# A change to a kernel

A Trainium2 kernel in raw Bass. Each change is traced through the code before it is run; then its result is given, and at the end why.

## The inputs

The reference program's inputs, by name, type and shape:

~~~text
x: float32 [16, 112, 256]
ctx_1024: float32 [16, 375, 256]
mask_Bx1xSxS2_ff1: float32 [16, 1, 112, 375]
g_xattn: float32 [2]
g_ffn: float32 [2]
L0_xattn_Wq: float32 [256, 1024]
L0_xattn_Wk: float32 [256, 1024]
L0_xattn_Wv: float32 [256, 1024]
L0_xattn_Wo: float32 [1024, 256]
L0_xattn_bo: float32 [256]
L0_ffn_w_gate: float32 [768, 256]
L0_ffn_w_up: float32 [768, 256]
L0_ffn_w_down: float32 [256, 768]
L1_xattn_wq_w: float32 [256, 256]
L1_xattn_wq_b: float32 [256]
L1_xattn_wk_w: float32 [256, 256]
L1_xattn_wk_b: float32 [256]
L1_xattn_wv_w: float32 [256, 256]
L1_xattn_wv_b: float32 [256]
L1_xattn_wo_w: float32 [256, 256]
L1_xattn_wo_b: float32 [256]
L1_ffn_norm_weight: float32 [256]
L1_ffn_router_w: float32 [8, 256]
L1_ffn_sw1: float32 [256, 1024]
L1_ffn_sb1: float32 [1024]
L1_ffn_sw2: float32 [1024, 256]
L1_ffn_sb2: float32 [256]
L1_ffn_ew1: float32 [8, 256, 1024]
L1_ffn_eb1: float32 [8, 1024]
L1_ffn_ew2: float32 [8, 1024, 256]
L1_ffn_eb2: float32 [8, 256]
~~~

## The kernel

This version passes the check below. Parts that the changes do not touch are left out, as marked.

~~~python
import concourse.bass as bass
from concourse import mybir
from contextlib import ExitStack
F32 = mybir.dt.float32
F16 = mybir.dt.float16
U32 = mybir.dt.uint32
I32 = mybir.dt.int32
ALU = mybir.AluOpType
ACT = mybir.ActivationFunctionType
AX = mybir.AxisListType
B, S, D, NC = 16, 112, 256, 375
T = B * S
KD = D // 128
NKV, KV = 3, 125
# ... lines 15 to 21 left out
HC1 = FF1 // 128
E = 8
MAXT = (2 * T + E * 127) // 128
ROW = D + 1 + E
W1N, W2N = KD * FF1, HC1 * D
# ... lines 27 to 32 left out
GW = TG * S
NP = H // 2
WS = 32.0
# ... lines 36 to 38 left out
def wait(eng, sem, n):
    if not (isinstance(n, int) and n <= 0):
        eng.wait_ge(sem, n)
# ... lines 42 to 49 left out
    def sb(name, shape, dt=F32):
        return ctx.enter_context(nc.sbuf_tensor(name, shape, dt))
# ... lines 52 to 64 left out
        sb, ps, sem = make_allocators(nc, ctx)
# ... lines 66 to 80 left out
def norm_phase(nc, tag, x_res, ident32, xh, xl, n_out=None, rms_w=None, quant=None, weights=((), 0), start=None,
               quantiser=None):
    with ExitStack() as ctx:
        sb, ps, sem = make_allocators(nc, ctx)
# ... lines 85 to 109 left out
        def _(sp):
# ... lines 111 to 114 left out
            for i, (src, hi, lo) in enumerate(loads):
                wait(sp, w_lo, i - (SB - 1))
# ... lines 117 to 119 left out
        def _(dve):
# ... lines 121 to 174 left out
            if quantiser is not None:
                quantiser.low(dve)
# ... lines 177 to 188 left out
        def _(act):
            def split(i):
# ... lines 191 to 193 left out
                nc.scalar.activation(st, st, ACT.Copy, scale=WS).then_inc(scaled, 1)
                act.wait_ge(scaled, i + 1)
                nc.scalar.activation(hi, st, ACT.Copy).then_inc(w_hi, 1)
# ... lines 197 to 210 left out
            for j in range(NG * KD):
                g, k = j // KD, j % KD
                act.wait_ge(transposed, j + 1)
                nc.scalar.activation(xh[:, k, g * GW:(g + 1) * GW], tp[:, j % 4, 0:GW],
                                     ACT.Copy).then_inc(hi_done, 1)
            if quantiser is not None:
                quantiser.high(act)
# ... lines 218 to 239 left out
def attention0_phase(nc, A, x_res, xh, xl, ident32, tanh_g, ctx16, start):
    SC = float(DH0) ** -0.5 / (WS * WS)
    PW = 384
    with ExitStack() as ctx:
        sb, ps, sem = make_allocators(nc, ctx)
# ... lines 245 to 301 left out
        def _(sp):
            sp.dma_start(ctx32[:], A["ctxT"][:, :, 0:NC].rearrange("k p n -> p k n")).then_inc(ctx_in, 16)
            sp.dma_start(bo[:], A["L0_xattn_bo"].partition_broadcast(S)).then_inc(bo_in, 16)
            for b in range(B):
# ... lines 306 to 309 left out
                wait(sp, ctx_kept, 16 * b)
# ... lines 311 to 313 left out
        def _(pe):
# ... lines 315 to 342 left out
            def job(name, b):
                i = NUMBER[name, b]
                wait(pe, job_lo, i - 1)
# ... lines 346 to 354 left out
            def scores(g):
                b, p = divmod(g, NP)
                pe.wait_ge(job_lo, max(NUMBER[f"K{p}", b], NUMBER[f"Q{p // 4}", b]) + 1)
                wait(pe, exp_done, 2 * g)
                c = b % 2
                for n, (q, k) in enumerate(((qh, kh), (qh, kl), (ql, kh))):
                    for i in range(2):
                        r = slice(64 * i, 64 * i + 64)
                        mm = nc.tensor.matmul(ps_s[:, i, 0:NC], q[r, c, p, :], k[r, c, p, :],
                                              start=(n == 0), stop=(n == 2))
                        if n == 2:
                            mm.then_inc(scored, 1)
            def transposes(g):
                for i in range(2):
                    pe.wait_ge(exp_done, 2 * g + i + 1)
                    wait(pe, pt_lo, 2 * (g - 1) + i + 1)
                    for t in range(NKV):
                        mm = nc.tensor.transpose(ps_t[:, i, t * S:(t + 1) * S],
                                                 p32[:, g % 2, i, t * KV:t * KV + 128], ident32[0:S, 0:S])
                    mm.then_inc(p_transposed, 1)
            def weighted_values(g):
                b, p = divmod(g, NP)
                for i in range(2):
                    h = 2 * p + i
                    pe.wait_ge(pt_lo, 2 * g + i + 1)
                    if h == 0:
                        pe.wait_ge(job_lo, NUMBER["V02", b] + 1)
                        wait(pe, o_ready, 2 * b - 1)
                    if h == 8:
                        pe.wait_ge(job_lo, NUMBER["V12", b] + 1)
                        wait(pe, o_ready, 2 * b)
# ... lines 386 to 406 left out
        def _(act):
            def high(name, b):
                i = NUMBER[name, b]
                bank, c = i % 2, b % 2
                act.wait_ge(job_done, i + 1)
                if name[0] == "V":
                    h, t = int(name[1]), int(name[2])
                    last = nc.scalar.activation(vh[:, t, h * 512:(h + 1) * 512], ps_j[0:KV, bank, :], ACT.Copy)
                elif name[0] == "K":
                    last = nc.scalar.activation(kh[:, c, int(name[1]), :], ps_j[:, bank, 0:NC], ACT.Copy)
                elif name[0] == "Q":
                    p = 4 * int(name[1])
                    last = nc.scalar.activation(qh[:, c, p:p + 4, 0:S], ps_j[:, bank, 0:4 * S].rearrange(
                        "p (h s) -> p h s", h=4), ACT.Copy)
                else:
                    k = 4 * int(name[2])
                    last = nc.scalar.activation(flat(oth[:, k:k + 4, :]), ps_j[:, bank, 0:4 * S], ACT.Copy)
                last.then_inc(job_hi, 1)
            def exponentials(g):
                for i in range(2):
                    act.wait_ge(max_ready, 2 * g + i + 1)
                    h = 2 * (g % NP) + i
                    nc.scalar.activation(p32[:, g % 2, i, 0:NC], ps_s[0:S, i, 0:NC], ACT.Exp,
                                         bias=nb[:, g % 2, i:i + 1], scale=SC,
                                         accum_out=rsum[:, h:h + 1]).then_inc(exp_done, 1)
            def transposed_high(g):
                for i in range(2):
                    act.wait_ge(p_transposed, 2 * g + i + 1)
                    wait(act, pv_done, 2 * (g - 2) + i + 1)
                    nc.scalar.activation(pt[:, g % 2, i, 0, :, 0:S], ps_t[0:KV, i, 0:NKV * S].rearrange(
                        "p (t s) -> p t s", t=NKV), ACT.Copy).then_inc(pt_hi, 1)
            act.wait_ge(ctx_in, 16)
            nc.scalar.activation(cx[:, 0, 0, :, :], ctx32[:], ACT.Copy).then_inc(ctx_hi, 1)
            act.wait_ge(zeroed, 4)
            for name, b in FIRST:
                high(name, b)
            for g in range(SLOTS):
# ... lines 444 to 446 left out
                for name, b in js[:1]:
                    high(name, b)
                if g < G:
                    exponentials(g)
                for name, b in js[1:]:
                    high(name, b)
# ... lines 453 to 470 left out
        def _(dve):
            link = Chain(dve, chain)
            def low(name, b):
                i = NUMBER[name, b]
                bank, c = i % 2, b % 2
                if name == "W":
                    dve.wait_ge(job_done, i + 1)
                    nc.vector.scalar_tensor_tensor(out=x_res[:, b, :], in0=ps_j[0:S, bank, 0:D], scalar=gate[:],
                                                   in1=x_res[:, b, :], op0=ALU.mult, op1=ALU.add).then_inc(job_lo, 1)
                    return
                dve.wait_ge(job_hi, HI_NUMBER[name, b] + 1)
                if name[0] == "V":
                    h, t = int(name[1]), int(name[2])
                    hc = slice(h * 512, (h + 1) * 512)
                    last = nc.vector.tensor_tensor(vl[:, t, hc], ps_j[0:KV, bank, :], vh[:, t, hc], ALU.subtract)
                elif name[0] == "K":
                    p = int(name[1])
                    last = nc.vector.tensor_tensor(kl[:, c, p, :], ps_j[:, bank, 0:NC], kh[:, c, p, :], ALU.subtract)
                elif name[0] == "Q":
                    p = 4 * int(name[1])
                    last = nc.vector.tensor_tensor(
                        ql[:, c, p:p + 4, 0:S], ps_j[:, bank, 0:4 * S].rearrange("p (h s) -> p h s", h=4),
                        qh[:, c, p:p + 4, 0:S], ALU.subtract)
                else:
                    k = 4 * int(name[2])
                    last = nc.vector.tensor_tensor(flat(otl[:, k:k + 4, :]), ps_j[:, bank, 0:4 * S],
                                                   flat(oth[:, k:k + 4, :]), ALU.subtract)
                last.then_inc(job_lo, 1)
            def maxima(g):
                for i in range(2):
                    dve.wait_ge(scored, 2 * g + i + 1)
                    wait(dve, max_ready, 2 * (g - 1) + i + 1)
# ... lines 503 to 509 left out
            def normalise(g):
                b, half = g // NP, (g % NP) // 4
                hh = slice(8 * half, 8 * half + 8)
                dve.wait_ge(exp_done, 2 * g + 2)
                link(nc.vector.reciprocal(rinv[:, hh], rsum[:, hh]))
                dve.wait_ge(pv_done, 2 * g + 2)
                nc.vector.tensor_tensor(
                    on[:, 512 * half:512 * half + 512].rearrange("p (h d) -> p h d", h=8),
                    ps_o[0:S, half, :].rearrange("p (h d) -> p h d", h=8),
                    rinv[:, hh].unsqueeze(2).to_broadcast([S, 8, DH0]), ALU.mult).then_inc(o_ready, 1)
# ... lines 520 to 523 left out
            link(nc.vector.tensor_scalar(gate[:], tanh_g[0:S, 0:1], 1.0 / (WS * WS), None, ALU.mult))
            dve.wait_ge(zeroed, 4)
            for name, b in FIRST:
                low(name, b)
            dve.wait_ge(bo_added, B)
            for g in range(SLOTS):
# ... lines 530 to 532 left out
                for name, b in js[:1]:
                    low(name, b)
# ... lines 535 to 538 left out
                for name, b in js[1:]:
                    low(name, b)
def feed_forward0_phase(nc, A, x_res, xh, xl, ident32, tanh_g):
    with ExitStack() as ctx:
        sb, ps, sem = make_allocators(nc, ctx)
# ... lines 544 to 558 left out
        names = ("job_done", "copied", "reduced", "mx_part", "mx_all", "chain", "scal", "g_rounded", "g_int",
                 "sig_done", "u_rounded", "t_done", "g2_rounded", "w_done", "o_rounded", "o_split", "down_done",
                 "x_done", "sig_raw", "g2_int", "o_hi")
        (job_done, copied, reduced, mx_part, mx_all, chain, scal, g_rounded, g_int, sig_done, u_rounded, t_done,
         g2_rounded, w_done, o_rounded, o_split, down_done, x_done,
         sig_raw, g2_int, o_hi) = (sem(f"f0_{n}") for n in names)
        NJ = 2 * OC0
        KU = 1.0 / WS
        block = ctx.enter_context(nc.Block())
        @block.tensor
        def _(pe):
            def group(g):
                for j in range(NJ):
                    w, o = (wup, wgt)[j // OC0], j % OC0
                    wait(pe, copied, g * NJ + (j - 5))
                    mm = products(nc, pj[:, j % 6, 0:GW], [
                        (w[:, 0, k, o * 128:(o + 1) * 128], w[:, 1, k, o * 128:(o + 1) * 128],
                         xh[:, k, bass.ds(g * GW, GW)], xl[:, k, bass.ds(g * GW, GW)]) for k in range(KD)])
                    mm.then_inc(job_done, 1)
# ... lines 578 to 580 left out
            for t in range(B):
# ... lines 582 to 586 left out
                mm = products(nc, po[0:S, t % 2, 0:D], [
                    (oh[:, g, o, i * S:(i + 1) * S], ol[:, g, o, i * S:(i + 1) * S],
                     wdn[:, 0, o, :], wdn[:, 1, o, :]) for o in range(OC0)])
                mm.then_inc(down_done, 1)
        def gate_sigmoid(act, o):
# ... lines 592 to 594 left out
            nc.scalar.activation(sg_t[:, o % 2, :], G[:, o, :], ACT.Sigmoid, scale=sc[:, 3:4]).then_inc(sig_raw, 1)
            act.wait_ge(sig_raw, o + 1)
            nc.scalar.activation(sg_t[:, o % 2, :], sg_t[:, o % 2, :], ACT.Identity, bias=m_c[:], scale=UQ
                                 ).then_inc(sig_done, 1)
        @block.scalar
        def _(act):
            with act.Fori(0, NG) as g:
                for j in range(NJ):
                    dst, o = (U, G)[j // OC0], j % OC0
                    act.wait_ge(job_done, g * NJ + (j + 1))
                    nc.scalar.activation(dst[:, o, bass.ds(g * GW, GW)], pj[:, j % 6, 0:GW], ACT.Copy
                                         ).then_inc(copied, 1)
            act.wait_ge(scal, 1)
            for o in range(OC0):
                nc.scalar.activation(G[:, o, :], G[:, o, :], ACT.Identity, bias=m_c[:], scale=sc[:, 2:3]
# ... lines 610 to 614 left out
            for o in range(OC0 + 1):
                if o < OC0:
                    nc.scalar.activation(G[:, o, :], G[:, o, :], ACT.Identity, bias=m_c[:], scale=sc[:, 5:6]
                                         ).then_inc(g2_rounded, 1)
                if o >= 1:
                    act.wait_ge(g2_rounded, o)
                    nc.scalar.activation(G[:, o - 1, :], G[:, o - 1, :], ACT.Identity, bias=m_neg[:]
                                         ).then_inc(g2_int, 1)
            act.wait_ge(scal, 3)
            for g in range(NG):
                cc = slice(g * GW, (g + 1) * GW)
                nc.scalar.activation(G[:, :, cc], G[:, :, cc], ACT.Identity, bias=m_c[:], scale=sc[:, 7:8]
                                     ).then_inc(o_rounded, 1)
                act.wait_ge(o_rounded, g + 1)
                nc.scalar.activation(oh[:, g, :, :], G[:, :, cc], ACT.Identity, bias=m_neg[:]).then_inc(o_hi, 1)
# ... lines 630 to 649 left out
        def add_down(dve, g):
            for t in range(g * TG, (g + 1) * TG):
                dve.wait_ge(down_done, t + 1)
# ... lines 653 to 655 left out
        def _(dve):
# ... lines 657 to 669 left out
            def scale_of(raw_max, unit, scale, inv):
                link(nc.vector.tensor_tensor(sc[:, 15:16], raw_max, unit, ALU.mult))
                link(nc.vector.tensor_scalar(scale, sc[:, 15:16], 1.0 / QMAX, 1e-12, ALU.mult, ALU.max))
                link(nc.vector.reciprocal(sc[:, 14:15], scale))
# ... lines 674 to 711 left out
class WeightQuantiser:
# ... lines 713 to 739 left out
    def spread(self, a, m):
        one = self.per_block(a, m)
        return one.unsqueeze(2).to_broadcast([128, one.shape[1], QBLK])
# ... lines 743 to 748 left out
        link = Chain(dve, self.chain)
# ... lines 750 to 762 left out
    def add_magic(self, act, m):
        act.wait_ge(self.divided, m + 1)
        c = self.cols[m]
        self.nc.scalar.activation(self.q[:, c], self.q[:, c], ACT.Identity, bias=self.magic[:]
# ... lines 767 to 778 left out
    def transpose(self, pe):
        for n, (m, k, c0, srcs) in enumerate(self.groups):
            pe.wait_ge(self.ready, m + 1)
            wait(pe, self.lo_done, n - 3)
            for i, s in enumerate(srcs):
                mm = self.nc.tensor.transpose(self.tp[:, n % 4, i * 128:(i + 1) * 128], self.q[:, s:s + 128],
                                              self.ident32[:])
            mm.then_inc(self.transposed, 1)
    def high(self, act):
        for n, (m, k, c0, srcs) in enumerate(self.groups):
            w = 128 * len(srcs)
            act.wait_ge(self.transposed, n + 1)
            self.nc.scalar.activation(self.out[m][:, 0, k, c0:c0 + w], self.tp[:, n % 4, 0:w], ACT.Copy, scale=WS
                                      ).then_inc(self.hi_done, 1)
    def low(self, dve):
        for n, (m, k, c0, srcs) in enumerate(self.groups):
            w = 128 * len(srcs)
            dve.wait_ge(self.hi_done, n + 1)
            self.nc.vector.scalar_tensor_tensor(out=self.out[m][:, 1, k, c0:c0 + w], in0=self.tp[:, n % 4, 0:w],
                                                scalar=WS, in1=self.out[m][:, 0, k, c0:c0 + w], op0=ALU.mult,
                                                op1=ALU.subtract).then_inc(self.lo_done, 1)
def attention1_phase(nc, A, x_res, xh, xl, ident32, ident16, tanh_g, ctx16):
    SC = float(DH1) ** -0.5 / (WS * WS)
    FILL = -1.0e9 / SC
    HG = 8
    HD = HG * DH1
    VW = DH1 + 1
    PW = 384
    with ExitStack() as ctx:
        sb, ps, sem = make_allocators(nc, ctx)
# ... lines 809 to 814 left out
        bias = sb("a1_bias", [128, 3, KD])
# ... lines 816 to 866 left out
        def _(sp):
            def load(b):
# ... lines 869 to 872 left out
                wait(sp, masked, NP * (b - 1))
# ... lines 874 to 880 left out
        def _(pe):
            def job(name, b):
                i, c = NUMBER[name, b], b % 2
                wait(pe, job_lo, i)
# ... lines 885 to 914 left out
            def scores(g):
# ... lines 916 to 918 left out
                wait(pe, masked, g)
                for n, (q, k) in enumerate(((qh, kh), (qh, kl), (ql, kh))):
                    for i in range(2):
                        r = 2 * (p % 4 // 2) + i
                        rows = slice(32 * r, 32 * r + 32)
                        mm = nc.tensor.matmul(ps_s[:, i, 0:NC], q[rows, c, p % 2, half, :], k[rows, c, half, :],
                                              start=(n == 0), stop=(n == 2))
                        if n == 2:
                            mm.then_inc(scored, 1)
            def transposes(g):
                wait(pe, pt_lo, g - 1)
                for i in range(2):
                    pe.wait_ge(exp_done, 2 * g + i + 1)
                    for t in range(NKV):
                        mm = nc.tensor.matmul(ps_t[:, 2 * (g % 2) + i, t * S:(t + 1) * S],
                                              p32[:, g % 2, i, t * KV:t * KV + 128], ident32[0:S, 0:S],
                                              start=(t == 0), stop=(t == NKV - 1), is_transpose=True)
                mm.then_inc(p_transposed, 1)
            def take_high(g):
                pe.wait_ge(pt_hi, g + 1)
                for i in range(2):
                    mm = nc.tensor.matmul(ps_t[:, 2 * (g % 2) + i, 0:NKV * S], neg16[0:KV, :],
                                          pt[:, g % 2, 0, i, :, 0:S], start=False, stop=True, skip_group_check=True)
                mm.then_inc(hi_taken, 1)
            def weighted_values(g):
# ... lines 944 to 946 left out
                if p == 0:
                    pe.wait_ge(job_lo, NUMBER["V0", b] + 1)
                    wait(pe, o_ready, b)
                if p == 4:
                    pe.wait_ge(job_lo, NUMBER["V1", b] + 1)
                for i, h in enumerate(heads(p)):
                    mm = products(nc, ps_o[:, h * VW:(h + 1) * VW], [
                        (pt[:, g % 2, 0, i, t, :], pt[:, g % 2, 1, i, t, :], vh[:, c, t, h, :], vl[:, c, t, h, :])
                        for t in range(NKV)])
                mm.then_inc(pv_done, 1)
# ... lines 957 to 971 left out
        def _(act):
            def high(name, b):
                i, c = NUMBER[name, b], b % 2
                act.wait_ge(job_done, i + 1)
                if name[0] == "V":
                    h = int(name[1])
                    nc.scalar.activation(
                        vh[:, c, :, h * HG:(h + 1) * HG, 0:DH1],
                        ps_j[0:KV, 0:NKV * HD].rearrange("p (t h d) -> p t h d", t=NKV, h=HG), ACT.Copy
                    ).then_inc(job_hi, 1)
                elif name[0] == "K":
                    h = int(name[1])
                    nc.scalar.activation(kh[:, c, h, :], ps_j[:, 0:NC], ACT.Identity, bias=bias[:, 1, h:h + 1]
                                         ).then_inc(job_hi, 1)
                elif name == "Q":
                    for par in range(2):
                        for k in range(KD):
                            nc.scalar.activation(q32[:, par, k, :], ps_j[:, k * S:(k + 1) * S], ACT.Identity,
                                                 bias=bias_q[:, par, k:k + 1], scale=own[:, par:par + 1]
                                                 ).then_inc(q_masked, 1)
                    act.wait_ge(q_masked, 2 * KD * (b + 1))
                    nc.scalar.activation(qh[:, c, :, :, 0:S], q32[:], ACT.Copy).then_inc(job_hi, 1)
                else:
                    for k in range(KD):
                        last = nc.scalar.activation(oth[:, k, :], ps_j[:, k * S:(k + 1) * S], ACT.Identity,
                                                    bias=bias[:, 2, k:k + 1])
                    last.then_inc(job_hi, 1)
            def exponentials(g):
                for i in range(2):
                    act.wait_ge(max_ready, 2 * g + i + 1)
                    nc.scalar.activation(p32[:, g % 2, i, 0:NC], s2[:, g % 2, i, :], ACT.Exp,
                                         bias=nb[:, g % 2, i:i + 1], scale=-1.0).then_inc(exp_done, 1)
            def transposed(g):
                return ps_t[0:KV, 2 * (g % 2):2 * (g % 2) + 2, 0:NKV * S].rearrange("p i (t s) -> p i t s", t=NKV)
            def probabilities_high(g):
                act.wait_ge(p_transposed, g + 1)
                wait(act, pv_done, g - 1)
                nc.scalar.activation(pt[:, g % 2, 0, :, :, 0:S], transposed(g), ACT.Copy).then_inc(pt_hi, 1)
            def probabilities_low(g):
                act.wait_ge(hi_taken, g + 1)
                nc.scalar.activation(pt[:, g % 2, 1, :, :, 0:S], transposed(g), ACT.Copy).then_inc(pt_lo, 1)
            act.wait_ge(small_in, 32)
            nc.scalar.mul(bias[:], bias_in[:], WS).then_inc(bias_ready, 1)
            act.wait_ge(bias_ready, 3)
            act.wait_ge(zeroed, CONSTS)
            for name, b in FIRST:
                high(name, b)
            for g in range(SLOTS):
                if 0 <= g - 1 < G:
                    probabilities_high(g - 1)
                for name, b in slot_job(g):
                    if name != "W":
                        high(name, b)
# ... lines 1025 to 1044 left out
        def _(dve):
# ... lines 1046 to 1049 left out
            def low(name, b):
                i, c = NUMBER[name, b], b % 2
                if name == "W":
                    dve.wait_ge(job_done, i + 1)
                    dve.wait_ge(bo_added, b + 1)
                    nc.vector.scalar_tensor_tensor(out=x_res[:, b, :], in0=ps_j[0:S, 0:D], scalar=gate[:],
                                                   in1=x_res[:, b, :], op0=ALU.mult, op1=ALU.add).then_inc(job_lo, 1)
                    return
                dve.wait_ge(job_hi, HI_NUMBER[name, b] + 1)
                if name[0] == "V":
                    hh = slice(int(name[1]) * HG, int(name[1]) * HG + HG)
                    for t in range(NKV):
                        last = nc.vector.tensor_tensor(
                            vl[:, c, t, hh, 0:DH1],
                            ps_j[0:KV, t * HD:(t + 1) * HD].rearrange("p (h d) -> p h d", h=HG),
                            vh[:, c, t, hh, 0:DH1], ALU.subtract)
                elif name[0] == "K":
                    h = int(name[1])
                    last = less(kl[:, c, h, :], ps_j[:, 0:NC], bias[:, 1, h:h + 1], kh[:, c, h, :])
                elif name == "Q":
                    last = nc.vector.tensor_tensor(ql[:, c, :, :, 0:S].rearrange("p a k s -> p (a k) s"),
                                                   q32[:].rearrange("p a k s -> p (a k) s"),
                                                   qh[:, c, :, :, 0:S].rearrange("p a k s -> p (a k) s"),
                                                   ALU.subtract)
                else:
                    for k in range(KD):
                        last = less(otl[:, k, :], ps_j[:, k * S:(k + 1) * S], bias[:, 2, k:k + 1], oth[:, k, :])
                last.then_inc(job_lo, 1)
            def maxima(g):
# ... lines 1079 to 1082 left out
                wait(dve, max_ready, 2 * (g - 1))
                r = g % 2
                nc.vector.tensor_tensor(s1[:, r], ps_s[0:S, :, 0:NC],
                                        maskt[:, b % 2:b % 2 + 1, :].to_broadcast([S, 2, NC]), ALU.mult
# ... lines 1087 to 1089 left out
                wait(dve, exp_done, 2 * (g - 1))
                nc.vector.memset(pad[:], 0.0)
                for i in range(2):
                    nc.vector.tensor_tensor_reduce(
                        out=s2[:, r, i, :], in0=s1[:, r, i, :], in1=fill[:, r, i, :], scale=-SC,
                        scalar=3.0e38, op0=ALU.add, op1=ALU.min, accum_out=nb[:, r, i:i + 1]
                    ).then_inc(max_ready, 1)
            def normalise(b):
# ... lines 1098 to 1100 left out
                nc.vector.tensor_tensor(on[:].rearrange("p (h d) -> p h d", h=H), o[:, :, 0:DH1],
                                        rinv[:].unsqueeze(2).to_broadcast([S, H, DH1]), ALU.mult).then_inc(o_ready, 1)
            dve.wait_ge(bias_ready, 1)
            dve.wait_ge(own_made, 6)
            for par in range(2):
                nc.vector.tensor_scalar(bias_q[:, par, :], bias[:, 0, :], own[:, par:par + 1], None, ALU.mult
                                        ).then_inc(bias_ready, 1)
            nc.vector.tensor_scalar(bo_g[:], bo[:], tanh_g[0:S, 1:2], None, ALU.mult).then_inc(bo_scaled, 1)
            link(nc.vector.tensor_scalar(gate[:], tanh_g[0:S, 1:2], 1.0 / (WS * WS), None, ALU.mult))
            dve.wait_ge(zeroed, CONSTS)
            for name, b in FIRST:
                low(name, b)
            for g in range(SLOTS):
                if g < G:
                    maxima(g)
                for name, b in slot_job(g):
                    low(name, b)
# ... lines 1118 to 1129 left out
def router_phase(nc, A, xh, xl, rw, norm, slot_idx, tile_expert, tile_hot, wT, b2, xg, acc, stage, arrived,
                 ident32, tanh_g):
    with ExitStack() as ctx:
        sb, ps, sem = make_allocators(nc, ctx)
# ... lines 1134 to 1139 left out
        num_e, num_t = sb("r_num_e", [128, E]), sb("r_num_t", [128, MAXT])
        den, rden = sb("r_den", [S, B]), sb("r_rden", [S, B])
        hot = sb("r_hot", [S, 2, B, E])
        both = sb("r_both", [S, B, E], F16)
        share = sb("r_share", [S, 2, B])
        wts, tmp = sb("r_wts", [S, B, E]), sb("r_tmp", [S, B, E])
        before = sb("r_before", [S, 128], F16)
# ... lines 1147 to 1154 left out
        reach = sb("r_reach", [128, MAXT, E - 1])
        tile_ex = sb("r_tile_ex", [128, MAXT])
# ... lines 1157 to 1165 left out
        def _(sp):
# ... lines 1167 to 1170 left out
            sp.dma_start(xg.rearrange("(p r) d -> p r d", p=128),
                         zeros[:].unsqueeze(1).to_broadcast([128, MAXT, ROW])).then_inc(cleared, 16)
# ... lines 1173 to 1175 left out
        def _(pool):
# ... lines 1177 to 1183 left out
            nc.gpsimd.iota(num_t[:], pattern=[[1, MAXT]], base=0, channel_multiplier=0,
# ... lines 1185 to 1192 left out
        def _(pe):
            for t in range(B):
                tt = slice(t * S, (t + 1) * S)
                mm = products(nc, pr[0:S, t * E:(t + 1) * E], [
                    (xh[:, k, tt], xl[:, k, tt], rw[:, 0, k, :], rw[:, 1, k, :]) for k in range(KD)])
            mm.then_inc(logits, 1)
            pe.wait_ge(consts, 1)
            pe.wait_ge(both_ready, 1)
            for i, m in enumerate((before, ones)):
                mm = nc.tensor.matmul(pc[:, i, 0:B * E], m[:], both[:].rearrange("p t e -> p (t e)"),
                                      start=True, stop=True)
            mm.then_inc(ranked, 1)
            pe.wait_ge(wts_ready, 1)
            for t in range(B):
                mm = nc.tensor.transpose(pT[0:E, t // 4, (t % 4) * S:(t % 4 + 1) * S], wts[:, t, :],
                                         ident32[0:S, 0:S])
            mm.then_inc(transposed, 1)
        @block.scalar
        def _(act):
            act.wait_ge(logits, 1)
            nc.scalar.activation(ex[:], pr[0:S, 0:B * E].rearrange("p (t e) -> p t e", t=B), ACT.Exp,
                                 scale=-1.0 / WS).then_inc(exp_done, 1)
            act.wait_ge(b2_in, 16)
            nc.scalar.activation(b2[:, 0], b2_32[:], ACT.Copy, scale=WS).then_inc(b2_hi, 1)
            act.wait_ge(consts, 1)
            act.wait_ge(transposed, 1)
            nc.scalar.activation(wT[0:E, 0].rearrange("p (g t) s -> p g (t s)", g=4), pT[0:E, :, 0:4 * S],
                                 ACT.Copy).then_inc(wT_hi, 1)
        @block.vector
        def _(dve):
# ... lines 1223 to 1234 left out
            for i in range(2):
                link(nc.vector.tensor_tensor(hot[:, i], num_e[0:S].unsqueeze(1).to_broadcast([S, B, E]),
                                             idxf[:, :, i:i + 1].to_broadcast([S, B, E]), ALU.is_equal))
# ... lines 1238 to 1241 left out
            for i in range(2):
                link(nc.vector.tensor_tensor(share[:, i], top[:, :, i], rden[:], ALU.mult))
                link(nc.vector.tensor_tensor((wts, tmp)[i][:], hot[:, i],
                                             share[:, i].unsqueeze(2).to_broadcast([S, B, E]), ALU.mult))
            link(nc.vector.tensor_tensor(wts[:], wts[:], tmp[:], ALU.add))
            nc.vector.tensor_scalar(norm[:, :, D + 1:ROW], wts[:], tanh_g[0:S, 3:4], 1.0 / WS, ALU.mult, ALU.mult
# ... lines 1248 to 1270 left out
            link(nc.vector.tensor_tensor(slot[:], slot[:], base[0:S].unsqueeze(1).to_broadcast([S, B, E]), ALU.add))
# ... lines 1272 to 1275 left out
            link(nc.vector.tensor_tensor(reach[:], num_t[:].unsqueeze(2).to_broadcast([128, MAXT, E - 1]),
                                         run[:, 0:E - 1].unsqueeze(1).to_broadcast([128, MAXT, E - 1]), ALU.is_ge))
            link(nc.vector.tensor_reduce(tile_ex[:], reach[:], AX.X, ALU.add))
            nc.vector.tensor_copy(tile_expert[:], tile_ex[0:1, :])
            nc.vector.tensor_tensor(tile_hot[:], num_e[:].unsqueeze(1).to_broadcast([128, MAXT, E]),
                                    tile_ex[:].unsqueeze(2).to_broadcast([128, MAXT, E]), ALU.is_equal)
            dve.wait_ge(b2_hi, 1)
            nc.vector.scalar_tensor_tensor(out=b2[:, 1], in0=b2_32[:], scalar=WS, in1=b2[:, 0], op0=ALU.mult,
# ... lines 1284 to 1287 left out
def shared_expert_phase(nc, A, x_res, xh, xl, norm, wh, wl, wT, b2, slot_idx, tile_hot, tile_b1, xg, stage, arrived,
                        tanh_g):
    LAG, RING = 3, 4
    PER = NCH // 4
    with ExitStack() as ctx:
        sb, ps, sem = make_allocators(nc, ctx)
        b1 = sb("s_b1", [128, E + 1, HC1])
        bsel = sb("s_bsel", [128, MAXT, E])
        gate = sb("s_gate", [S, 1])
        h32 = sb("s_h32", [128, 2, GW])
        hh, hl = sb("s_hh", [128, RING, GW], F16), sb("s_hl", [128, RING, GW], F16)
        p1 = ps("s_p1", [128, 4, 512])
        p2 = ps("s_p2", [128, TG, 512])
        names = ("b1_in", "w_hi", "w_lo", "up_done", "relu_done", "h_hi", "h_lo", "down_done", "bias_chain",
                 "added", "gate_made", "scattered")
        (b1_in, w_hi, w_lo, up_done, relu_done, h_hi, h_lo, down_done, bias_chain, added, gate_made,
# ... lines 1304 to 1308 left out
        def _(sp):
            sp.dma_start(b1[:], A["b1T"]).then_inc(b1_in, 16)
            for q in range(LB, NCH):
                wait(sp, w_lo, q - (LB - 1))
# ... lines 1313 to 1325 left out
        def _(act):
            def split(e, slot, q):
                act.wait_ge(arrived[q % LB], (e + 1) * (16 * NCH // LB) + 16 * (q // LB + 1))
                nc.scalar.activation(place(wh, slot, q), stage[:, q % LB, :], ACT.Copy, scale=WS).then_inc(w_hi, 1)
# ... lines 1330 to 1332 left out
            def group(g, weights):
                for j in range(HC1):
                    n = g * HC1 + j
                    act.wait_ge(up_done, n + 1)
                    wait(act, h_lo, n - 1)
                    nc.scalar.activation(h32[:, j % 2, :], p1[:, j % 4, 0:GW], ACT.Relu, bias=b1[:, E, j:j + 1],
                                         scale=1.0 / WS).then_inc(relu_done, 1)
                    act.wait_ge(relu_done, n + 1)
                    wait(act, down_done, n - (RING - 1))
                    nc.scalar.activation(hh[:, j % RING, :], h32[:, j % 2, :], ACT.Copy).then_inc(h_hi, 1)
                    if j // 4 < weights:
                        for q in range(j % 4 * PER, (j % 4 + 1) * PER):
                            split(g * 2 + j // 4, g * 2 + j // 4, q)
            group(0, 2)
            with act.Fori(1, NG - 1) as g:
                group(g, 2)
            group(NG - 1, 1)
            act.wait_ge(down_done, NG * HC1)
            for q in range(NCH):
                split(E - 1, E - 1, q)
        @block.vector
        def _(dve):
            def split(e, slot, q):
                dve.wait_ge(w_hi, e * NCH + (NCH + q + 1))
                nc.vector.scalar_tensor_tensor(out=place(wl, slot, q), in0=stage[:, q % LB, :], scalar=WS,
                                               in1=place(wh, slot, q), op0=ALU.mult, op1=ALU.subtract
                                               ).then_inc(w_lo, 1)
            nc.vector.tensor_scalar(gate[:], tanh_g[0:S, 3:4], 1.0 / WS, None, ALU.mult).then_inc(gate_made, 1)
            for q in range(NCH):
                split(-1, E - 1, q)
# ... lines 1363 to 1371 stand in the diff
                for i in range(TG):
                    xt = x_res[:, bass.ds(g * TG + i, 1), :].rearrange("p a d -> p (a d)")
                    nc.vector.scalar_tensor_tensor(out=xt, in0=p2[0:S, i, 0:D], scalar=gate[:], in1=xt,
                                                   op0=ALU.mult, op1=ALU.add).then_inc(added, 1)
            def group(g, weights, first=False):
                for j in range(HC1):
                    dve.wait_ge(h_hi, g * HC1 + (j + 1))
                    nc.vector.tensor_tensor(hl[:, j % RING, :], h32[:, j % 2, :], hh[:, j % RING, :], ALU.subtract
                                            ).then_inc(h_lo, 1)
                    if j == LAG - 1 and not first:
                        add(g - 1)
                    if j // 4 < weights:
                        for q in range(j % 4 * PER, (j % 4 + 1) * PER):
                            split(g * 2 + j // 4, g * 2 + j // 4, q)
                    if first:
                        choose_bias(j)
            dve.wait_ge(b1_in, 16)
            group(0, 2, first=True)
# ... lines 1390 to 1396 left out
        def _(pe):
            w1h, w1l = (w[:, E - 1, 0:W1N].rearrange("p (k n) -> p k n", k=KD) for w in (wh, wl))
            w2h, w2l = (w[:, E - 1, W1N:].rearrange("p (k n) -> p k n", k=HC1) for w in (wh, wl))
            pe.wait_ge(w_lo, W1N // CH)
            def second(g, j):
                if j == 0:
                    wait(pe, added, g * TG)
# ... lines 1404 to 1407 left out
                pe.wait_ge(h_lo, g * HC1 + (j + 1))
                for i in range(TG):
                    ii, r = slice(i * S, (i + 1) * S), j % RING
                    for part, (a, b) in enumerate(((hh, w2h), (hh, w2l), (hl, w2h))):
                        mm = nc.tensor.matmul(p2[0:S, i, 0:D], a[:, r, ii], b[:, j, :], start=False,
                                              stop=(j == HC1 - 1 and part == 2))
                mm.then_inc(down_done, 1)
            def group(g, first=False):
                for j in range(HC1):
                    wait(pe, relu_done, g * HC1 + (j - 3))
                    jj = slice(j * 128, (j + 1) * 128)
                    products(nc, p1[:, j % 4, 0:GW], [
                        (w1h[:, k, jj], w1l[:, k, jj], xh[:, k, bass.ds(g * GW, GW)], xl[:, k, bass.ds(g * GW, GW)])
                        for k in range(KD)]).then_inc(up_done, 1)
                    if j == LAG and first:
                        pe.wait_ge(w_lo, NCH)
                    if j >= LAG:
                        second(g, j - LAG)
                    elif not first:
                        second(g - 1, j + HC1 - LAG)
            group(0, first=True)
            with pe.Fori(1, NG) as g:
                group(g)
            for j in range(HC1 - LAG, HC1):
                second(NG - 1, j)
def routed_experts_phase(nc, x_res, wh, wl, tile_expert, tile_hot, tile_b1, xg, acc, out, ident32):
    XR, HR, YR = 3, 3, 3
    LAG = 2
    with ExitStack() as ctx:
# ... lines 1437 to 1443 stand in the diff
        spare, picked = sb("e_spare", [128, 2, 1]), sb("e_picked", [128, 2, E])
        share, target = sb("e_share", [128, MAXT, 1]), sb("e_target", [128, MAXT, 1], U32)
# ... lines 1446 to 1454 stand in the diff
        @block.sync
        def _(sp):
            for i in range(MAXT):
                wait(sp, x_transposed, i - XR + 1)
                wait(sp, row_read, i - XR + 1)
                sp.dma_start(xt32[:, i % XR, :], xg[i * 128:(i + 1) * 128, :]).then_inc(xt_in[i % XR], 16)
                if i == XR - 1:
                    sp.dma_start(acc[0:T, :].rearrange("(t p) d -> p t d", p=S), x_res[:]).then_inc(based, 16)
            sp.wait_ge(y_out, 16 * MAXT)
            sp.dma_start(out.rearrange("t p d -> (t p) d"), acc[0:T, :]).then_inc(stored, 16)
            sp.wait_ge(stored, 16)
        @block.tensor
        def _(pe):
            wfh, wfl = (w[:].rearrange("p e n -> p (e n)") for w in (wh, wl))
            first = {}
            def expert(i):
                first[i] = pe.snap(pe.value_load(tile_expert[0:1, i:i + 1], min_val=0, max_val=E - 1) * WN)
            def transpose(i):
                pe.wait_ge(xt_in[i % XR], 16 * (i // XR + 1))
                wait(pe, x_lo, i - 1)
                for k in range(KD):
                    mm = nc.tensor.transpose(px[:, i % 2, k * 128:(k + 1) * 128],
                                             xt32[:, i % XR, k * 128:(k + 1) * 128], ident32[:])
                mm.then_inc(x_transposed, 1)
            def up(i, j):
# ... lines 1480 to 1493 stand in the diff
                if j % 4 == 0:
                    pe.wait_ge(h_lo, 2 * i + j // 4 + 1)
                at = first[i] + (W1N + j * D)
                jj, r = slice(j * 128, (j + 1) * 128), i % HR
                h, l = wfh[:, bass.ds(at, D)], wfl[:, bass.ds(at, D)]
                for n, (a, w) in enumerate(((hh, h), (hl, h), (hh, l))):
                    mm = nc.tensor.matmul(p2[:, i % 2, 0:D], a[:, r, jj], w, start=(j == 0 and n == 0),
                                          stop=(j == HC1 - 1 and n == 2))
                if j == HC1 - 1:
                    mm.then_inc(down_done, 1)
            expert(0)
            transpose(0)
            for i in range(MAXT + LAG):
                if i + 1 < MAXT:
                    expert(i + 1)
                for j in range(HC1):
                    if i < MAXT:
# ... lines 1511 to 1537 stand in the diff
                dve.wait_ge(x_hi, i + 1)
                nc.vector.tensor_tensor(xtl[:, i % 2, :], px[:, i % 2, 0:D], xth[:, i % 2, :], ALU.subtract
                                        ).then_inc(x_lo, 1)
            def read_row(i):
                row, r = xt32[:, i % XR, :], i % 2
                dve.wait_ge(xt_in[i % XR], 16 * (i // XR + 1))
                wait(dve, row_read, i - 1)
                nc.vector.tensor_scalar(spare[:, r, :], row[:, D:D + 1], 0.0, lane[:], ALU.is_equal, ALU.mult)
                nc.vector.tensor_tensor(picked[:, r, :], row[:, D + 1:ROW], tile_hot[:, i, :], ALU.mult
                                        ).then_inc(row_parts, 1)
                dve.wait_ge(row_parts, i + 1)
                nc.vector.scalar_tensor_tensor(out=target[:, i, :], in0=spare[:, r, :], scalar=float(T),
# ... lines 1550 to 1558 stand in the diff
                dve.wait_ge(row_read, i + 1)
                wait(dve, y_out, 16 * (i - YR + 1))
                nc.vector.tensor_scalar(y[:, i % YR, :], p2[:, i % 2, 0:D], share[:, i, :], None, ALU.mult
                                        ).then_inc(y_ready, 1)
# ... lines 1563 to 1588 stand in the diff
                           allow_small_or_imprecise_dtypes=True).then_inc(laned, 1)
            pool.wait_ge(based, 16)
            for i in range(MAXT):
                pool.wait_ge(y_ready, i + 1)
                wait(pool, y_out, 16 * i)
                nc.gpsimd.indirect_dma_start(acc, bass.IndirectOffsetOnAxis(target[:, i, :], 0),
                                             y[:, i % YR, :], None, compute_op=ALU.add).then_inc(y_out, 16)
def moe_phase(nc, A, x_res, xh, xl, ident32, tanh_g, xg, acc, out):
    with ExitStack() as ctx:
        sb, ps, sem = make_allocators(nc, ctx)
        tile_hot = sb("tile_hot", [128, MAXT, E])
        slot_idx = sb("slot_idx", [S, 2, B], U32)
        tile_expert = sb("tile_expert", [1, MAXT], I32)
        tile_b1 = sb("tile_b1", [128, MAXT, HC1])
        wT, b2 = sb("wT", [E + 1, 2, B, S], F16), sb("b2", [E + 1, 2, D], F16)
        wh, wl = sb("wh", [128, E, WN], F16), sb("wl", [128, E, WN], F16)
        with ExitStack() as c2:
            norm = c2.enter_context(nc.sbuf_tensor("norm", [S, B, ROW], F32))
            stage = c2.enter_context(nc.sbuf_tensor("w_stage", [128, LB, CH], F32))
            arrived = [c2.enter_context(nc.semaphore(f"w_in{i}")) for i in range(LB)]
            with ExitStack() as c3:
# ... lines 1610 to 1613 left out
                router_phase(nc, A, xh, xl, rw, norm, slot_idx, tile_expert, tile_hot, wT, b2, xg, acc, stage,
                             arrived, ident32, tanh_g)
            shared_expert_phase(nc, A, x_res, xh, xl, norm, wh, wl, wT, b2, slot_idx, tile_hot, tile_b1, xg, stage,
                                arrived, tanh_g)
        routed_experts_phase(nc, x_res, wh, wl, tile_expert, tile_hot, tile_b1, xg, acc, out, ident32)
def program(nc, A, out):
    with ExitStack() as ctx:
        sb, ps, sem = make_allocators(nc, ctx)
# ... lines 1622 to 1625 left out
        xg = nc.dram_tensor("slots_in", (MAXT * 128, ROW), F32, kind="Internal").ap()
# ... lines 1627 to 1635 left out
def lay_out(inputs, np):
# ... lines 1637 to 1647 left out
    a["b1T"] = np.concatenate([g["L1_ffn_eb1"], g["L1_ffn_sb1"][None]]).reshape(E + 1, HC1, 128).transpose(2, 0, 1)
# ... lines 1649 to 1669 left out
~~~

## The check

Each version is built for the chip and then run in the instruction-level simulator with its race detector on. The run must end, and the outputs must be finite and agree with the reference within bounds. A version can fail by a data race, a semaphore race, a deadlock, NaN or inf, wrong values, a read of memory that it has not written, or a refusal by the build. The simulator fills memory that was never written with NaN and refuses most reads of bytes that still belong to an earlier tile.

## Change 1, to the kernel above

~~~diff
--- before.py
+++ after.py
@@ -1363,9 +1363,8 @@
             dve.wait_ge(gate_made, 1)
             link = Chain(dve, bias_chain)
             def choose_bias(j):
-                link(nc.vector.scalar_tensor_tensor(out=bsel[:], in0=tile_hot[:], scalar=WS,
-                                                    in1=b1[:, 0:E, j].unsqueeze(1).to_broadcast([128, MAXT, E]),
-                                                    op0=ALU.mult, op1=ALU.mult))
+                link(nc.vector.tensor_tensor(bsel[:], tile_hot[:],
+                                             b1[:, 0:E, j].unsqueeze(1).to_broadcast([128, MAXT, E]), ALU.mult))
                 link(nc.vector.tensor_reduce(tile_b1[:, :, j], bsel[:], AX.X, ALU.add))
             def add(g):
                 dve.wait_ge(down_done, g * HC1 + HC1)
@@ -1437,7 +1436,7 @@
         sb, ps, sem = make_allocators(nc, ctx)
         xt32 = sb("e_xt32", [128, XR, ROW])
         xth, xtl = sb("e_xth", [128, 2, D], F16), sb("e_xtl", [128, 2, D], F16)
-        hb, h32 = sb("e_hb", [128, 2, 512]), sb("e_h32", [128, 2, 512])
+        h32 = sb("e_h32", [128, 4, 512])
         hh, hl = sb("e_hh", [128, HR, FF1], F16), sb("e_hl", [128, HR, FF1], F16)
         y = sb("e_y", [128, YR, D])
         lane = sb("e_lane", [128, 1])
@@ -1446,9 +1445,9 @@
         px = ps("e_px", [128, 2, 512])
         p1 = ps("e_p1", [128, 4, 512])
         p2 = ps("e_p2", [128, 2, 512])
-        names = ("x_transposed", "x_hi", "x_lo", "up_done", "biased", "relu_done", "h_hi", "h_lo", "down_done",
+        names = ("x_transposed", "x_hi", "x_lo", "up_done", "relu_done", "h_hi", "h_lo", "down_done",
                  "y_ready", "y_out", "based", "laned", "row_parts", "row_read", "stored")
-        (x_transposed, x_hi, x_lo, up_done, biased, relu_done, h_hi, h_lo, down_done, y_ready, y_out, based, laned,
+        (x_transposed, x_hi, x_lo, up_done, relu_done, h_hi, h_lo, down_done, y_ready, y_out, based, laned,
          row_parts, row_read, stored) = (sem(f"e_{n}") for n in names)
         xt_in = [sem(f"e_xt_in{i}") for i in range(XR)]
         block = ctx.enter_context(nc.Block())
@@ -1480,14 +1479,13 @@
                 if j == 0:
                     pe.wait_ge(x_lo, i + 1)
                 if j % 4 == 0:
-                    wait(pe, biased, 2 * (i - 2) + j // 4 + 1)
+                    wait(pe, relu_done, HC1 * (i - 2) + j + 4)
                 at = [first[i] + (k * FF1 + j * 128) for k in range(KD)]
                 mm = products(nc, p1[:, 2 * (i % 2) + j // 4, (j % 4) * 128:(j % 4 + 1) * 128], [
                     (wfh[:, bass.ds(at[k], 128)], wfl[:, bass.ds(at[k], 128)],
                      xth[:, i % 2, k * 128:(k + 1) * 128], xtl[:, i % 2, k * 128:(k + 1) * 128])
                     for k in range(KD)])
-                if j % 4 == 3:
-                    mm.then_inc(up_done, 1)
+                mm.then_inc(up_done, 1)
             def down(i, j):
                 if j == 0:
                     wait(pe, y_ready, i - 1)
@@ -1511,27 +1509,38 @@
                         up(i, j)
                     if i >= LAG:
                         down(i - LAG, j)
-                    if j == HC1 // 2 and i + 1 < MAXT:
+                    if j == HC1 // 2 - 1 and i + 1 < MAXT:
                         transpose(i + 1)
         @block.scalar
         def _(act):
             def split_x(i):
                 act.wait_ge(x_transposed, i + 1)
-                wait(act, up_done, 2 * (i - 1))
+                wait(act, up_done, HC1 * (i - 1))
                 nc.scalar.activation(xth[:, i % 2, :], px[:, i % 2, 0:D], ACT.Copy).then_inc(x_hi, 1)
+            def relu(i, j):
+                c = j // 4
+                act.wait_ge(up_done, HC1 * i + j + 1)
+                if j % 4 == 0:
+                    wait(act, h_lo, 2 * (i - 2) + c + 1)
+                nc.scalar.activation(h32[:, 2 * (i % 2) + c, (j % 4) * 128:(j % 4 + 1) * 128],
+                                     p1[:, 2 * (i % 2) + c, (j % 4) * 128:(j % 4 + 1) * 128], ACT.Relu,
+                                     bias=tile_b1[:, i, j:j + 1], scale=1.0 / WS).then_inc(relu_done, 1)
+            def high(i, c):
+                act.wait_ge(relu_done, HC1 * i + 4 * c + 4)
+                wait(act, down_done, i - HR + 1)
+                nc.scalar.activation(hh[:, i % HR, c * 512:(c + 1) * 512], h32[:, 2 * (i % 2) + c, :], ACT.Copy
+                                     ).then_inc(h_hi, 1)
             split_x(0)
             for i in range(MAXT):
-                for c in range(2):
-                    n = i * 2 + c
-                    act.wait_ge(biased, n + 1)
-                    wait(act, h_lo, n - 1)
-                    nc.scalar.activation(h32[:, c, :], hb[:, c, :], ACT.Relu, scale=1.0 / WS).then_inc(relu_done, 1)
-                    act.wait_ge(relu_done, n + 1)
-                    wait(act, down_done, i - HR + 1)
-                    nc.scalar.activation(hh[:, i % HR, c * 512:(c + 1) * 512], h32[:, c, :], ACT.Copy
-                                         ).then_inc(h_hi, 1)
-                    if c == 0 and i + 1 < MAXT:
+                for j in range(HC1):
+                    relu(i, j)
+                    if j == 0 and i >= 1:
+                        high(i - 1, 1)
+                    if j == 3 and i + 1 < MAXT:
                         split_x(i + 1)
+                    if j == 4:
+                        high(i, 0)
+            high(MAXT - 1, 1)
         @block.vector
         def _(dve):
             def split_x(i):
@@ -1550,9 +1559,9 @@
                                                in1=row[:, D:D + 1], op0=ALU.add, op1=ALU.add)
                 nc.vector.tensor_reduce(share[:, i, :], picked[:, r, :], AX.X, ALU.add).then_inc(row_read, 1)
             def low(i, c):
-                n = i * 2 + c
-                dve.wait_ge(h_hi, n + 1)
-                nc.vector.tensor_tensor(hl[:, i % HR, c * 512:(c + 1) * 512], h32[:, c, :],
+                dve.wait_ge(h_hi, 2 * i + c + 1)
+                wait(dve, down_done, i - HR + 1)
+                nc.vector.tensor_tensor(hl[:, i % HR, c * 512:(c + 1) * 512], h32[:, 2 * (i % 2) + c, :],
                                         hh[:, i % HR, c * 512:(c + 1) * 512], ALU.subtract).then_inc(h_lo, 1)
             def result(i):
                 dve.wait_ge(down_done, i + 1)
@@ -1563,26 +1572,17 @@
             dve.wait_ge(laned, 1)
             split_x(0)
             read_row(0)
-            for i in range(MAXT + LAG):
-                if i < MAXT:
-                    for c in range(2):
-                        n = i * 2 + c
-                        dve.wait_ge(up_done, n + 1)
-                        wait(dve, relu_done, n - 1)
-                        nc.vector.tensor_tensor(
-                            hb[:, c, :].rearrange("p (j s) -> p j s", j=4),
-                            p1[:, 2 * (i % 2) + c, :].rearrange("p (j s) -> p j s", j=4),
-                            tile_b1[:, i, 4 * c:4 * c + 4].unsqueeze(2).to_broadcast([128, 4, 128]), ALU.add
-                        ).then_inc(biased, 1)
-                        if c == 0 and i + 1 < MAXT:
-                            split_x(i + 1)
-                if i >= LAG:
-                    result(i - LAG)
+            for i in range(MAXT + LAG + 1):
+                if i > LAG:
+                    result(i - LAG - 1)
+                if 1 <= i <= MAXT:
+                    low(i - 1, 1)
+                if i + 1 < MAXT:
+                    split_x(i + 1)
                 if i < MAXT:
                     low(i, 0)
-                    if i + 1 < MAXT:
-                        read_row(i + 1)
-                    low(i, 1)
+                if i + 1 < MAXT:
+                    read_row(i + 1)
         @block.gpsimd
         def _(pool):
             nc.gpsimd.iota(lane[:], pattern=[[0, 1]], base=0, channel_multiplier=1,
~~~

### Trace

1. Hunks in order.
- `choose_bias`: `bsel` = `tile_hot` × `b1`, factor WS dropped; feeds `tile_b1`.
- Allocation: `hb` removed, `h32` grows from [128, 2, 512] to [128, 4, 512].
- Semaphores: `biased` removed.
- PE `up`: the reuse wait on `p1` becomes `relu_done >= HC1*(i-2)+j+4`; `up_done` increments for every j instead of every fourth.
- PE loop: `transpose(i+1)` moves from j == HC1//2 to j == HC1//2 − 1; touches `px`, `x_lo`.
- ACT: `split_x` waits `up_done >= HC1*(i-1)`; new `relu(i, j)` reads `p1` in 128-column pieces, with bias `tile_b1[:, i, j:j+1]`; new `high(i, c)`; new order.
- DVE `low`: reads `h32` slot 2*(i%2)+c, adds a `down_done` wait.
- DVE loop: bias add removed, new order, MAXT+LAG+1 trips.

2. Constants. The old code counts `up_done` as 2 per tile with `j % 4 == 3`, and `hh` is filled in two halves of 512, so HC1 = 8, FF1 = 1024. MAXT = (3584 + 1016)//128 = 35. `p1 = ps("e_p1", [128, 4, 512])`: if `ps` defaults to fp32 as `sb` does (its definition is left out), each index of dim 1 is 2 KiB, one bank. The fp32 matmul output on trn2 agrees with that. `px` 2 + `p1` 4 + `p2` 2 = 8 banks, unchanged. SBUF: `hb` + `h32` was 4 × 2 KiB, the new `h32` is 8 KiB; no growth.

3. Arithmetic. Old: relu((p1 + WS·b1)/WS). New: Relu(scale·p1 + bias) = relu(p1/WS + b1), equal once WS is dropped from `bsel`. In `up` the weight slice is the first operand of each tuple, so hidden units lie on partitions, and `tile_b1[:, i, j:j+1]` is a [128, 1] fp32 SBUF pointer, as in `bias=b1[:, E, j:j + 1]` of the shared expert. The old broadcast over s had the same meaning. `tile_b1` is fully written by `tensor_reduce` for j = 0..7 in the previous phase. The values match. In `choose_bias` both inputs are SBUF tiles from partition 0, one quadrant. The boundary between phases is in lines left out; the reader of `tile_b1` is now ACT, where it was DVE, and that ordering cannot be traced from the printed lines.

4. Does ACT read a bank of `p1` while PE still writes it? PE: `products(nc, p1[:, 2*(i%2) + j//4, (j%4)*128:(j%4+1)*128], ...)`, then `mm.then_inc(up_done, 1)` for each j. ACT: `act.wait_ge(up_done, HC1 * i + j + 1)`, then reads the same slice. Tile 0, bank index 0:
- j = 0: PE waits `x_lo >= 1`; `relu_done >= -12` is skipped. It writes columns 0:128; `up_done` = 1.
- ACT `relu(0,0)` needs `up_done >= 1` and starts reading bank 0, columns 0:128, all 128 partitions.
- j = 1: `j % 4 != 0` and `j != 0`, so no wait; `down` is not issued since i < LAG. PE writes bank 0, columns 128:256, all 128 partitions.
- j = 2, 3 likewise, against `relu(0,1)` and `relu(0,2)`.
No semaphore sits between `relu(0,0)` and the matmuls of `up(0,1)`. The Trainium skill, page "PSUM — Partial Sum Buffer", states that two engines on one bank and quadrant at once collide, also at different addresses, and that guarding goes by bank. The old code incremented only at `j % 4 == 3`, when the bank was complete. This is an unordered PE write against an ACT read of one bank, on the first tile.

5. Middle and last trips. i = 17, bank index 2: `up(17,0)` raises `up_done` to 137, `relu(17,0)` may start. PE goes on with `down(15,0)`, whose waits are `y_ready >= 14` and `h_lo >= 31`; neither depends on `relu(17,0)`, since `h_lo` = 31 comes from `low(15,0)`. Then `up(17,1)` writes bank 2. Same pair at i = 34, bank index 0. Six of eight j per tile have this exposure.

6. Reuse of `p1` across tiles. `up(2,0)` waits `relu_done >= 4`: relu(0,0..3), all readers of bank 0. `up(2,4)` waits 8: bank 1's readers. `up(34,4)` waits 8·32 + 8 = 264, the last relu of tile 32. Closed by that wait.

7. `h32`. `relu(i, 4c)` waits `h_lo >= 2(i-2)+c+1`. `low` runs in order (0,0), (0,1), (1,0), so that count is `low(i-2,c)`, the DVE reader of the slot; it followed `h_hi` of `high(i-2,c)`, the ACT reader. `high(i,c)` waits `relu_done >= 8i+4c+4`, which covers its four writers on the same engine. ACT issues high(0,0), high(0,1), high(1,0), so `h_hi >= 2i+c+1` names the right copy, and through it the relu writes are ordered before `low`. All four slots are written in full before the first read.

8. `hh`, `hl`, ring of 3. `high(i,c)` and `low(i,c)` wait `down_done >= i-2`, the end of down(i−3), last reader of slot i%3. `down(i,j)` waits `h_lo >= 2i+c+1`. Sound.

9. `xth`, `xtl`, `px`. ACT `split_x(m)` waits `up_done >= 8(m-1)`: all of up(m−2), the last readers of slot m%2. DVE `split_x` follows `x_hi`, which carries that order to `xtl`. `transpose(m)` waits `x_lo >= m-1`, the last reader of `px` slot m%2. Moving it one j earlier leaves these waits intact.

10. Removed block's waits: `up_done >= n+1` (replaced by the finer wait of step 4), `relu_done >= n-1` (guarded `hb`, now gone).

11. Deadlock? PE trip i: up(i,0) needs `x_lo` i+1, from DVE trip i−1. down(i−2,0) needs `y_ready >= i-3`, result(i−4), first in DVE trip i−1, which needs `down_done >= i-3` from PE trip i−2. down(i−2,4) needs low(i−2,1), DVE trip i−1, after high(i−2,1), issued behind relu(i−1,0). ACT trip i: high(i−1,1) needs `down_done >= i-3`; split_x(i+1) needs transpose(i+1) at PE (i, j=3), which needs `x_lo >= i` and `xt_in`; high(i,0) needs down(i−3), PE trip i−1. The load of tile m waits `row_read >= m-2`, read_row(m−3), the end of DVE trip m−4. Every wait points to earlier work. The end: DVE runs i = 0..37; result(34) at i = 37, low(34,1) at i = 35, after the final `high(34,1)`; down(34,4) needs `h_lo >= 70` = 2·35. `y_ready` reaches 35. No cycle.

12. Semaphore races. Each of `up_done`, `relu_done`, `h_hi`, `h_lo` has one incrementing engine. Matmuls complete in program order, per the Trainium skill, page "TensorE: Matmul & The Clock Gate". `up_done` and `relu_done` reach 280, against 70 before; the Trainium skill does not say what a semaphore's largest value is, so no finding rests on it.

13. Weighing. Values, space, ring reuse and progress hold up. The one fault shown by the printed lines is step 4: the missing order between `relu(0,0)` reading `p1` bank 0 and `up(0,1)` writing it exists on every schedule and arises on the first tile. The forecast is failure as a PSUM bank conflict, a data race.

Verdict before the run: it fails with a data race (chance of passing: 6 in 100).

### Result

The version failed with a data race.

~~~text
PsumBankConflict: PSUM bank conflict (core 0): Activation READ(e_p1) and the earlier PE WRITE(e_p1) both use PSUM bank 2, partitions 0-31, and nothing orders them: the earlier instruction is PE instruction #13142 and engine Activation is only synchronized with PE instructions through #13134.
Prior Instruction I-25583 :  PE Matmult out=[dt.float32@e_p1_set+256:[[2048, 128], [1, 128]]] in=[dt.float16@e_xtl_set:[[512, 128], [1, 128]], dt.float16@wh_set:R[PE_tmp_25580][[32768, 128], [1, 128]]] start_tensor_calc=False stop_tensor_calc=False tile_size=(128, 128) tile_position=(0, 0) 
Current Instruction I-35412 : ACT Activation wait:S[e_up_done]>=1 out=[dt.float32@e_h32_set:[[2048, 128], [1, 128]]] in=[dt.float32@e_p1_set:[[2048, 128], [1, 128]], dt.float32@tile_b1_set:[[280, 128], [1, 1]], 0.03125, 0] func=ActivationFunctionType.Relu  update:S[e_relu_done]++1
~~~

## Trying a fix

Step 4 found this fault. The wait `e_up_done` >= 1 belongs to `relu(0, 0)`; the PE write at `e_p1_set+256` is column 256, so `up(0, 2)`, the j = 2 case that step lists. PE #13142 lies beyond the synchronized #13134, and both instructions use PSUM bank 2.

~~~diff
--- before.py
+++ after.py
@@ -1486,5 +1486,6 @@
                      xth[:, i % 2, k * 128:(k + 1) * 128], xtl[:, i % 2, k * 128:(k + 1) * 128])
                     for k in range(KD)])
-                mm.then_inc(up_done, 1)
+                if j % 4 == 3:
+                    mm.then_inc(up_done, 1)
             def down(i, j):
                 if j == 0:
@@ -1516,9 +1517,9 @@
             def split_x(i):
                 act.wait_ge(x_transposed, i + 1)
-                wait(act, up_done, HC1 * (i - 1))
+                wait(act, up_done, 2 * (i - 1))
                 nc.scalar.activation(xth[:, i % 2, :], px[:, i % 2, 0:D], ACT.Copy).then_inc(x_hi, 1)
             def relu(i, j):
                 c = j // 4
-                act.wait_ge(up_done, HC1 * i + j + 1)
+                act.wait_ge(up_done, 2 * i + c + 1)
                 if j % 4 == 0:
                     wait(act, h_lo, 2 * (i - 2) + c + 1)
~~~

Each `relu` now follows the fourth `up` of its bank, while `relu_done` holds off that bank's reuse two tiles later. `up_done` ends at 70, and `split_x(i + 1)` waits for 2 * i, all of `up(i - 1, ...)`. The later start of `relu` makes no cycle: `relu(i, 0)` needs `up(i, 3)`, before `transpose(i + 1)`; `high(i, 0)` needs `up(i, 7)`, which needs only earlier tiles' `low`. The left-out phase boundary guarding `tile_b1` remains a small risk. Chance of passing: 91 in 100.

The patched version passed the check.

The pass confirms that `relu` waiting for its whole bank closes the conflict, with no deadlock in the simulator; nothing was run on a chip. The patch cures the fault and gives up `relu` running beside the later `up` calls of its bank. The forecast's "needs only earlier tiles' `low`" is false: `up(i, 7)` also stands behind waits on `x_lo`, `relu_done` and `y_ready`, and `transpose(i + 1)`'s on `xt_in`. All of these were met.

## Why change 1 failed

The deciding rule comes from the Trainium skill, page "PSUM — Partial Sum Buffer": two engines on one bank and quadrant must be ordered, even at disjoint columns. Before the change, DVE read `p1` only after an increment made under `if j % 4 == 3`, when the bank was complete.

On a chip (not run), an overlap would raise `PSUM_COLLISION`, with wrong data likely read, as that page states.

The trace in hindsight. Step 4 decided it, and it holds.

The message reports `up(0,2)` against `relu(0,0)`. Steps 4 and 13 name other pairs that the same missing wait leaves open: `up(0,1)` against `relu(0,0)`, and in step 4 also `up(0,2)` against `relu(0,1)` and `up(0,3)` against `relu(0,2)`. So "the j = 2 case that step lists", in the text before the patch, fits the writer but not the reader.

Step 2 rested on the left-out `ps`; the message prints `e_p1` as float32 with row step 2048 = 4 × 512, and `tile_b1` with 280 = 35 × 8. Step 3 left the phase boundary for `tile_b1` open, and step 12 left open whether a count may reach 280. The patched version keeps the ACT read of `tile_b1` and still takes `relu_done` to 280, while `up_done` ends at 70 again, so both points are settled in the simulator only. The trace named no second fault, and the run of the patched version showed none.

To carry over. When a semaphore increment after matmuls is made finer so that a PSUM reader can start earlier, check that every matmul group that writes the same bank and quadrant is ordered against the read, not only the group that writes the columns it reads. Either the reader waits for the group, or the group waits for the reader, as `up` does here two tiles later through `relu_done`.
